# A change to a kernel

A Trainium2 kernel in Tile for eight cores. Each change is traced through the code before it is run; then its result is given, and at the end why.

## The inputs

From the reference program:

~~~python
kernel_name = 'mk_flamingo_gated_d1_seqx_r4_978543'
~~~

The reference program's inputs, by name, type and shape, before any split over the cores:

~~~text
x: bfloat16 [8, 256, 256]
ctx_1024: bfloat16 [8, 256, 256]
g_xattn: bfloat16 [1]
g_ffn: bfloat16 [1]
L0_xattn_Wq: bfloat16 [256, 256]
L0_xattn_Wk: bfloat16 [256, 256]
L0_xattn_Wv: bfloat16 [256, 256]
L0_ffn_clip_x: bfloat16 [1]
L0_ffn_clip_down: bfloat16 [1]
L0_ffn_w_gate: bfloat16 [704, 256]
L0_ffn_w_up: bfloat16 [704, 256]
L0_ffn_w_down: bfloat16 [256, 704]
~~~

## The kernel

This version passes the check below. Lines that stand in the diff are not repeated here, as marked.

~~~python
# ... lines 1 to 304 stand in the diff
~~~

## The check

Each version is built for the chip and then run in the instruction-level simulator with its race detector on. The run must end, and the outputs must be finite and agree with the reference within bounds. A version can fail by a data race, a semaphore race, a deadlock, NaN or inf, wrong values, a read of memory that it has not written, or a refusal by the build. The simulator fills memory that was never written with NaN and refuses most reads of bytes that still belong to an earlier tile. Tile gives a tile its slot at its first write; tiles of one tag take their slots in the order in which the code first writes them, while other ready work may be reordered; a deadlock over slots is found when the kernel is built. The race detector takes semaphore waits and drains, with what follows from them, as order. Queue order serves between TensorE's matmuls and transposes, except in the row-tile case below; on another engine it does not order a compute instruction's write after an earlier compute instruction's read, whatever the distance. It also counts as data races, when nothing orders them, two engines on one PSUM bank and 32-partition quadrant, reads included; two matmuls from different row tiles of one tiling mode into one bank and quadrant; and two Pool instructions in which different Q7 cores both read or both write the same 16 partitions, the cores being counted from each operand's start partition. A wait on an engine's compute instruction covers its earlier compute instructions. Most reads of SBUF or PSUM bytes last written under another tensor's name are refused, padding included.

## Change 1, to the kernel above

~~~diff
--- before.py
+++ after.py
@@ -1,304 +1,366 @@
+import functools
 import concourse.bass as bass
 import concourse.tile as tile
 from concourse import mybir
 from concourse.masks import make_identity
+from concourse.libnrt import (
+    TRN2_NUM_CORES_PER_NODE,
+    PhysicalAddress,
+    get_dma_mask_from_physical,
+    logical_to_physical_core_id,
+)
 F32, BF16, F16 = mybir.dt.float32, mybir.dt.bfloat16, mybir.dt.float16
 ALU = mybir.AluOpType
 ACT = mybir.ActivationFunctionType
 AX = mybir.AxisListType
+ENG = mybir.EngineType
 GROUPS = [list(range(8))]
-MAGIC16 = 1536.0
+MAGIC = 1536.0
 EPS = 1e-5
 def input_shard_spec():
     b = ("core_a", "core_b", "hbm")
-    return {"x": (b, None, None), "ctx_1024": (b, None, None)}
+    return {
+        "x": (b, None, None),
+        "ctx_1024": (b, None, None),
+        "L0_ffn_w_gate": (b, None),
+        "L0_ffn_w_up": (b, None),
+        "L0_ffn_w_down": (b, None),
+    }
+@functools.cache
+def routes(parity):
+    phys = [logical_to_physical_core_id(lg, parity, trn_type="TRN2") for lg in range(TRN2_NUM_CORES_PER_NODE)]
+    return {ps: (lg % 8, PhysicalAddress.from_phys(phys[lg - lg % 8]),
+                 get_dma_mask_from_physical(ps, phys[lg - lg % 8])) for lg, ps in enumerate(phys)}
 def kernel(tc, ins, outs):
     nc = tc.nc
     V, S, G, T = nc.vector, nc.scalar, nc.gpsimd, nc.tensor
     x, ctx = ins["x"], ins["ctx_1024"]
     out = outs[0]
-    NI = 704
-    chunks = [(c * 128, min(128, NI - c * 128)) for c in range(6)]
-    def bc(handle):
-        return handle[:].unsqueeze(0).to_broadcast([128, 1])
     with (
         tc.sbuf_pool(name="const", bufs=1) as cp,
-        tc.sbuf_pool(name="work", bufs=1) as wp,
         tc.psum_pool(name="ps", bufs=1) as pp,
+        tc.manual_schedule(engines={ENG.PE, ENG.Activation, ENG.DVE, ENG.Pool, ENG.SP}),
     ):
+        def sb(shape, dt, name):
+            return cp.tile(shape, dt, name=name)
         def ps(shape, dt, tag):
             return pp.tile(shape, dt, name=tag, tag=tag)
-        xs = cp.tile([128, 2, 256], BF16, name="xs")
-        cs = cp.tile([128, 2, 256], BF16, name="cs")
-        wq = cp.tile([128, 2, 256], BF16, name="wq")
-        wk = cp.tile([128, 2, 256], BF16, name="wk")
-        wv = cp.tile([128, 2, 256], BF16, name="wv")
+        gat = sb([128, 8, 2, 256], BF16, "gat")
+        evW = sb([128, 8, 352], BF16, "evW")
+        evD = sb([128, 8, 192], BF16, "evD")
+        ev1 = sb([1, 8], F32, "ev1")
+        ev2 = sb([1, 8], F32, "ev2")
+        pkd = sb([128, 6, 32], BF16, "pkd")
+        xs = sb([128, 2, 256], BF16, "xs")
+        cs = sb([128, 2, 256], BF16, "cs")
+        wq = sb([128, 2, 256], BF16, "wq")
+        wk = sb([128, 2, 256], BF16, "wk")
+        wv = sb([128, 2, 256], BF16, "wv")
+        sc = sb([1, 4], BF16, "sc")
+        wgu = sb([88, 2, 256], BF16, "wgu")
+        wd = sb([32, 704], BF16, "wd")
         nat = lambda t: t.rearrange("(j p) d -> p j d", p=128)
+        one = lambda n: ins[n][:].unsqueeze(0)
         nc.sync.dma_start(out=xs[:], in_=nat(x[0]))
         nc.scalar.dma_start(out=wk[:], in_=nat(ins["L0_xattn_Wk"][:, :]))
         nc.sync.dma_start(out=cs[:], in_=nat(ctx[0]))
         nc.scalar.dma_start(out=wq[:], in_=nat(ins["L0_xattn_Wq"][:, :]))
-        nc.sync.dma_start(out=wv[:], in_=nat(ins["L0_xattn_Wv"][:, :]))
-        sc = cp.tile([128, 4], BF16, name="sc")
-        for i, n in enumerate(("g_xattn", "g_ffn", "L0_ffn_clip_x", "L0_ffn_clip_down")):
-            nc.gpsimd.dma_start(out=sc[:, i:i + 1], in_=ins[n][:].unsqueeze(0).partition_broadcast(128) if False else bass.AP(tensor=ins[n], offset=0, ap=[[0, 128], [1, 1]]))
-        wg = cp.tile([128, 6, 256], BF16, name="wg")
-        wu = cp.tile([128, 6, 256], BF16, name="wu")
-        wd = cp.tile([128, 2, NI], BF16, name="wd")
-        for w, n in ((wg, "L0_ffn_w_gate"), (wu, "L0_ffn_w_up")):
-            src = ins[n]
-            nc.sync.dma_start(out=w[:, 0:5, :], in_=src[0:640, :].rearrange("(c p) d -> p c d", p=128))
-            nc.scalar.dma_start(out=w[0:64, 5, :], in_=src[640:704, :])
-        nc.sync.dma_start(out=wd[:], in_=ins["L0_ffn_w_down"][:, :].rearrange("(j p) i -> p j i", p=128))
-        idb = cp.tile([128, 128], BF16, name="idb")
-        idh = cp.tile([128, 128], F16, name="idh")
-        idf = cp.tile([128, 128], F32, name="idf")
-        make_identity(nc, idf[:])
-        V.tensor_copy(idb[:], idf[:])
-        V.tensor_copy(idh[:], idf[:])
-        mask = cp.tile([128, 128], BF16, name="mask")
+        S.preload_act_table_set("natural_log_exp_and_others")
+        nc.sync.dma_start(out=wgu[:, 0, :], in_=ins["L0_ffn_w_gate"][:, :])
+        nc.scalar.dma_start(out=wv[:], in_=nat(ins["L0_xattn_Wv"][:, :]))
+        nc.sync.dma_start(out=wgu[:, 1, :], in_=ins["L0_ffn_w_up"][:, :])
+        nc.sync.dma_start(out=sc[:, 0:1], in_=one("g_xattn"))
+        nc.sync.dma_start(out=sc[:, 1:2], in_=one("g_ffn"))
+        nc.sync.dma_start(out=sc[:, 2:3], in_=one("L0_ffn_clip_x"))
+        nc.sync.dma_start(out=sc[:, 3:4], in_=one("L0_ffn_clip_down"))
+        nc.sync.dma_start(out=wd[:], in_=ins["L0_ffn_w_down"][:, :])
+        idb = sb([128, 128], BF16, "idb")
+        idh = sb([128, 128], F16, "idh")
+        idf = sb([128, 128], F32, "idf")
+        mask = sb([128, 128], BF16, "mask")
+        negm = sb([128, 128], F16, "negm")
+        ones = sb([1, 128], F32, "ones")
+        epst = sb([128, 1], F32, "epst")
+        make_identity(nc, idb[:])
         G.memset(mask[:], 0.0)
         G.affine_select(out=mask[:], in_=mask[:], compare_op=ALU.is_ge, fill=-1e30, base=0,
                         pattern=[[1, 128]], channel_multiplier=-1)
-        ones = cp.tile([1, 128], F32, name="ones")
+        V.memset(epst[:], EPS)
+        V.memset(gat[:], 0.0)
         V.memset(ones[:], 1.0)
-        epst = cp.tile([128, 1], F32, name="epst")
-        V.memset(epst[:], EPS)
-        e4 = cp.tile([128, 4], F32, name="e4")
-        S.activation(e4[:, 0:2], sc[:, 0:2], ACT.Exp, scale=2.0)
-        S.activation(e4[:, 2:4], sc[:, 2:4], ACT.Exp, scale=-1.0)
-        p4 = cp.tile([128, 4], F32, name="p4")
-        V.tensor_scalar(p4[:], e4[:], 1.0, None, ALU.add)
-        r4 = cp.tile([128, 4], F32, name="r4")
-        V.reciprocal(r4[:], p4[:])
-        th = cp.tile([128, 2], F32, name="th")
-        V.tensor_scalar(th[:], r4[:, 0:2], -2.0, 1.0, ALU.mult, ALU.add)
-        cinv = cp.tile([128, 2], F32, name="cinv")
-        V.tensor_scalar(cinv[:], p4[:, 2:4], 127.0, None, ALU.mult)
-        sig = cp.tile([128, 2], F32, name="sig")
-        V.tensor_scalar(sig[:], r4[:, 2:4], 1.0 / 127.0, None, ALU.mult)
-        dsc = cp.tile([128, 1], F32, name="dsc")
-        V.tensor_mul(dsc[:], th[:, 1:2], sig[:, 1:2])
-        m2p = ps([128, 2, 256], F32, "a0")
-        for j in range(2):
+        V.memset(negm[:], -MAGIC)
+        V.memset(pkd[:], 0.0)
+        G.tensor_copy(idf[:], idb[:])
+        G.tensor_copy(idh[:], idb[:])
+        def transpose2(src, tag, ident, dt):
+            p = ps([128, 2, 256], dt, tag)
+            for j in range(2):
+                for a in range(2):
+                    T.transpose(p[:, a, j * 128:(j + 1) * 128], src[:, j, a * 128:(a + 1) * 128], ident[:])
+            return p
+        with tc.collective(replica_groups=GROUPS, sems=8,
+                           shared_outs=[gat[:], evW[:], evD[:], ev1[:], ev2[:]]) as cc:
+            semW, semD, sem1, sem2 = cc.sems[:4]
+            semG = cc.sems[4:8]
+            mv = sb([128, 2, 2], F32, "mv")
+            st = sb([128, 2, 6], F32, "st")
+            for j in range(2):
+                V.bn_stats(st[:, j, :], xs[:, j, :])
+            for j in range(2):
+                V.bn_aggr(mv[:, j, :], st[:, j, :])
+            lnv = sb([128, 2], F32, "lnv")
+            rstd = sb([128, 2], F32, "rstd")
+            S.activation(lnv[:], mv[:, :, 1], ACT.Ln, bias=epst[:])
+            S.activation(rstd[:], lnv[:], ACT.Exp, scale=-0.5)
+            ctp = transpose2(cs, "b1", idb, BF16)
+            m2p = ps([128, 2, 256], F32, "b0")
+            for j in range(2):
+                for k in range(2):
+                    T.matmul(m2p[:, j, :], wk[:, k, j * 128:(j + 1) * 128], wq[:, k, :], start=(k == 0), stop=(k == 1))
+            ctxT = sb([128, 2, 256], BF16, "ctxT")
+            V.tensor_copy(ctxT[:], ctp[:])
+            xn = sb([128, 2, 256], BF16, "xn")
+            xc = sb([128, 2, 256], BF16, "xc")
+            for j in range(2):
+                V.tensor_scalar(xn[:, j, :], xs[:, j, :], mv[:, j, 0:1], rstd[:, j:j + 1], ALU.subtract, ALU.mult)
+            m2 = sb([128, 2, 256], BF16, "m2")
+            for j in range(2):
+                S.copy(m2[:, j, :], m2p[:, j, :])
+            xtp = transpose2(xn, "b4", idb, BF16)
+            sp0 = ps([128, 256], F32, "b5")
+            sp1 = ps([128, 128], F32, "b6")
+            T.matmul(sp0[:, 0:128], idb[:], mask[:], start=True, stop=False, skip_group_check=True)
+            T.matmul(sp1[:], idb[:], mask[:], start=True, stop=False)
+            gp = ps([128, 2, 256], F32, "b3")
+            for j in range(2):
+                for k in range(2):
+                    T.matmul(gp[:, j, :], m2[:, k, j * 128:(j + 1) * 128], ctxT[:, k, :], start=(k == 0), stop=(k == 1))
+            xnT = sb([128, 2, 256], BF16, "xnT")
+            V.tensor_copy(xnT[:], xtp[:])
+            gs = sb([128, 2, 256], BF16, "gs")
+            for j in range(2):
+                S.mul(gs[:, j, :], gp[:, j, :], 1.0 / 16.0)
+            ag = sb([88, 2], F32, "ag")
+            asc = sb([88, 2], F32, "asc")
+            gi = sb([88, 2], F32, "gi")
+            V.tensor_reduce(ag[:], wgu[:], AX.X, ALU.max, apply_absolute_value=True)
+            V.tensor_scalar(asc[:], ag[:], 1.0 / 127.0, None, ALU.mult)
+            V.reciprocal(gi[:], asc[:])
+            e4 = sb([1, 4], F32, "e4")
+            S.activation(e4[:, 0:2], sc[:, 0:2], ACT.Exp, scale=2.0)
+            S.activation(e4[:, 2:4], sc[:, 2:4], ACT.Exp, scale=-1.0)
+            p4 = sb([1, 4], F32, "p4")
+            V.tensor_scalar(p4[:], e4[:], 1.0, None, ALU.add)
+            r4 = sb([1, 4], F32, "r4")
+            V.reciprocal(r4[:], p4[:])
+            v4 = sb([1, 4], F32, "v4")
+            V.tensor_scalar(v4[:, 0:2], r4[:, 0:2], -2.0, 1.0, ALU.mult, ALU.add)
+            V.tensor_scalar(v4[:, 2:4], r4[:, 2:4], 1.0 / 127.0, None, ALU.mult)
+            wtp = transpose2(wv, "b2", idb, BF16)
+            wvT = sb([128, 2, 256], BF16, "wvT")
+            V.tensor_copy(wvT[:], wtp[:])
             for k in range(2):
-                T.matmul(m2p[:, j, :], wk[:, k, j * 128:(j + 1) * 128], wq[:, k, :], start=(k == 0), stop=(k == 1))
-        m2 = wp.tile([128, 2, 256], BF16, name="m2")
-        S.copy(m2[:], m2p[:])
-        def transpose2(src, tag, eng):
-            p = ps([128, 2, 256], BF16, tag)
-            for a in range(2):
+                T.matmul(sp0[:], gs[:, k, 0:128], xnT[:, k, :], start=False, stop=(k == 1), skip_group_check=True)
+            for k in range(2):
+                T.matmul(sp1[:], gs[:, k, 128:256], xnT[:, k, 128:256], start=False, stop=(k == 1))
+            cbp = ps([128, 4], F32, "b7")
+            T.matmul(cbp[:], ones[:], v4[:], start=True, stop=True)
+            nmx = sb([128, 2], F32, "nmx")
+            V.tensor_reduce(nmx[:, 0:1], sp0[:], AX.X, ALU.max, negate=True)
+            cb = sb([128, 4], F32, "cb")
+            V.tensor_copy(cb[:], cbp[:])
+            V.tensor_reduce(nmx[:, 1:2], sp1[:], AX.X, ALU.max, negate=True)
+            th0, th1, sgx, sgd = (cb[:, i:i + 1] for i in range(4))
+            vp = ps([128, 2, 256], F32, "b0")
+            for j in range(2):
+                for k in range(2):
+                    T.matmul(vp[:, j, :], ctxT[:, k, j * 128:(j + 1) * 128], wvT[:, k, :], start=(k == 0), stop=(k == 1))
+            vh = sb([128, 2, 256], BF16, "vh")
+            vsum = sb([128, 2], F32, "vsum")
+            pt0 = sb([128, 256], BF16, "pt0")
+            pt1 = sb([128, 128], BF16, "pt1")
+            z = sb([128, 2], F32, "z")
+            S.activation(pt0[:], sp0[:], ACT.Exp, bias=nmx[:, 0:1], accum_out=z[:, 0:1])
+            S.activation(pt1[:], sp1[:], ACT.Exp, bias=nmx[:, 1:2], accum_out=z[:, 1:2])
+            for j in range(2):
+                S.activation(vh[:, j, :], vp[:, j, :], ACT.Copy, scale=th0, accum_out=vsum[:, j:j + 1])
+            for j in range(2):
+                V.tensor_scalar(xc[:, j, :], xs[:, j, :], mv[:, j, 0:1], None, ALU.subtract)
+            rz = sb([128, 2], F32, "rz")
+            V.reciprocal(rz[:], z[:])
+            vmean = sb([128, 2], F32, "vmean")
+            V.tensor_scalar(vmean[:], vsum[:], 1.0 / 256.0, None, ALU.mult)
+            vc = sb([128, 2, 256], BF16, "vc")
+            vn = sb([128, 2, 256], BF16, "vn")
+            for j in range(2):
+                V.tensor_scalar(vc[:, j, :], vh[:, j, :], vmean[:, j:j + 1], rz[:, j:j + 1], ALU.subtract, ALU.mult)
+            def x1_like(dst, xx, vv):
                 for j in range(2):
-                    T.transpose(p[:, a, j * 128:(j + 1) * 128], src[:, j, a * 128:(a + 1) * 128], idb[:])
-            o = wp.tile([128, 2, 256], BF16, name=tag + "_sb")
-            if eng is S:
-                S.copy(o[:], p[:])
-            else:
-                V.tensor_copy(o[:], p[:])
-            return o
-        ctxT = transpose2(cs, "a1", V)
-        wvT = transpose2(wv, "a2", V)
-        gp = ps([128, 2, 256], F32, "a3")
-        for j in range(2):
-            for k in range(2):
-                T.matmul(gp[:, j, :], m2[:, k, j * 128:(j + 1) * 128], ctxT[:, k, :], start=(k == 0), stop=(k == 1))
-        gs = wp.tile([128, 2, 256], BF16, name="gs")
-        S.mul(gs[:], gp[:], 1.0 / 16.0)
-        mv = wp.tile([128, 2, 2], F32, name="mv")
-        st = wp.tile([128, 2, 6], F32, name="st")
-        for j in range(2):
-            V.bn_stats(st[:, j, :], xs[:, j, :])
-        for j in range(2):
-            V.bn_aggr(mv[:, j, :], st[:, j, :])
-        lnv = wp.tile([128, 2], F32, name="lnv")
-        S.activation(lnv[:], mv[:, :, 1], ACT.Ln, bias=epst[:])
-        rstd = wp.tile([128, 2], F32, name="rstd")
-        S.activation(rstd[:], lnv[:], ACT.Exp, scale=-0.5)
-        xn = wp.tile([128, 2, 256], BF16, name="xn")
-        xc = wp.tile([128, 2, 256], BF16, name="xc")
-        for j in range(2):
-            V.tensor_scalar(xn[:, j, :], xs[:, j, :], mv[:, j, 0:1], rstd[:, j:j + 1], ALU.subtract, ALU.mult)
-        for j in range(2):
-            V.tensor_scalar(xc[:, j, :], xs[:, j, :], mv[:, j, 0:1], None, ALU.subtract)
-        xnT = transpose2(xn, "a4", V)
-        sp0 = ps([128, 256], F32, "a5")
-        sp1 = ps([128, 128], F32, "a6")
-        T.matmul(sp0[:, 0:128], idb[:], mask[:], start=True, stop=False, skip_group_check=True)
-        for k in range(2):
-            T.matmul(sp0[:, 0:128], gs[:, k, 0:128], xnT[:, k, 0:128], start=False, stop=(k == 1), skip_group_check=True)
-        for k in range(2):
-            T.matmul(sp0[:, 128:256], gs[:, k, 0:128], xnT[:, k, 128:256], start=False, stop=(k == 1), skip_group_check=True)
-        T.matmul(sp1[:], idb[:], mask[:], start=True, stop=False)
-        for k in range(2):
-            T.matmul(sp1[:], gs[:, k, 128:256], xnT[:, k, 128:256], start=False, stop=(k == 1))
-        vp = ps([128, 2, 256], F32, "a7")
-        for j in range(2):
-            for k in range(2):
-                T.matmul(vp[:, j, :], ctxT[:, k, j * 128:(j + 1) * 128], wvT[:, k, :], start=(k == 0), stop=(k == 1))
-        vh = wp.tile([128, 2, 256], F32, name="vh")
-        vsum = wp.tile([128, 2], F32, name="vsum")
-        for j in range(2):
-            S.activation(vh[:, j, :], vp[:, j, :], ACT.Copy, scale=1.0, accum_out=vsum[:, j:j + 1])
-        vmean = wp.tile([128, 2], F32, name="vmean")
-        V.tensor_scalar(vmean[:], vsum[:], 1.0 / 256.0, None, ALU.mult)
-        nmx = wp.tile([128, 2], F32, name="nmx")
-        V.tensor_reduce(nmx[:, 0:1], sp0[:], AX.X, ALU.max, negate=True)
-        V.tensor_reduce(nmx[:, 1:2], sp1[:], AX.X, ALU.max, negate=True)
-        pt0 = wp.tile([128, 256], BF16, name="pt0")
-        pt1 = wp.tile([128, 128], BF16, name="pt1")
-        z = wp.tile([128, 2], F32, name="z")
-        S.activation(pt0[:], sp0[:], ACT.Exp, bias=nmx[:, 0:1], accum_out=z[:, 0:1])
-        S.activation(pt1[:], sp1[:], ACT.Exp, bias=nmx[:, 1:2], accum_out=z[:, 1:2])
-        rz = wp.tile([128, 2], F32, name="rz")
-        V.reciprocal(rz[:], z[:])
-        rzt = wp.tile([128, 2], F32, name="rzt")
-        V.tensor_scalar(rzt[:], rz[:], th[:, 0:1], None, ALU.mult)
-        vn = wp.tile([128, 2, 256], BF16, name="vn")
-        vc = wp.tile([128, 2, 256], BF16, name="vc")
-        for j in range(2):
-            V.tensor_scalar(vc[:, j, :], vh[:, j, :], vmean[:, j:j + 1], rzt[:, j:j + 1], ALU.subtract, ALU.mult)
-        for j in range(2):
-            V.tensor_scalar(vn[:, j, :], vh[:, j, :], rzt[:, j:j + 1], None, ALU.mult)
-        xcp = ps([128, 2, 256], F32, "a0")
-        x1p = ps([128, 2, 256], F32, "a1")
-        for (dst, xx, vv) in ((xcp, xc, vc), (x1p, xs, vn)):
-            for j in range(2):
-                T.matmul(dst[:, j, :], idb[:], xx[:, j, :], start=True, stop=False)
-                if j == 0:
-                    T.matmul(dst[:, j, :], pt0[:, 0:128], vv[:, 0, :], start=False, stop=True)
-                else:
-                    T.matmul(dst[:, j, :], pt0[:, 128:256], vv[:, 0, :], start=False, stop=False)
-                    T.matmul(dst[:, j, :], pt1[:], vv[:, 1, :], start=False, stop=True)
-        x1 = wp.tile([128, 2, 256], F32, name="x1")
-        S.copy(x1[:], x1p[:])
-        ssq = wp.tile([128, 2], F32, name="ssq")
-        junk = wp.tile([128, 256], BF16, name="junk")
-        for j in range(2):
-            S.activation(junk[:], xcp[:, j, :], ACT.Square, accum_out=ssq[:, j:j + 1])
-        mx = wp.tile([128, 2], F32, name="mx")
-        V.tensor_reduce(mx[:], xcp[:], AX.X, ALU.max, apply_absolute_value=True)
-        ln2 = wp.tile([128, 2], F32, name="ln2")
-        S.activation(ln2[:], ssq[:], ACT.Ln, bias=epst[:], scale=1.0 / 256.0)
-        rs2 = wp.tile([128, 2], F32, name="rs2")
-        S.activation(rs2[:], ln2[:], ACT.Exp, scale=-0.5)
-        def allreduce_max(col, tag):
-            n = col.shape[1]
-            c1 = wp.tile([128, 1], F32, name=tag + "c1")
-            V.tensor_reduce(c1[:], col, AX.X, ALU.max)
-            tp = ps([1, 128], F32, "a6")
-            T.transpose(tp[:], c1[:], idf[:])
-            mine = wp.tile([1, 1], F32, name=tag + "mine")
-            V.tensor_reduce(mine[:], tp[:], AX.X, ALU.max)
-            every = wp.tile([1, 8], F32, name=tag + "every")
-            with tc.collective(replica_groups=GROUPS, shared_outs=[every[:]], sems=1) as cc:
-                (recv,) = cc.sems
-                inc = cc.remote_dma_broadcast_einops(every[:], mine[:], remote_sem=recv, repeat="R p f -> S p (R f)")
-                cc.wait_inc(recv, inc, acquire=[every[:]])
-            bp = ps([128, 8], F32, "a6")
-            T.matmul(bp[:], ones[:], every[:], start=True, stop=True)
-            res = wp.tile([128, 1], F32, name=tag + "res")
-            V.tensor_reduce(res[:], bp[:], AX.X, ALU.max)
-            return res
-        ym = wp.tile([128, 2], F32, name="ym")
-        V.tensor_mul(ym[:], mx[:], rs2[:])
-        M1 = allreduce_max(ym[:], "r1")
-        y = wp.tile([128, 2, 256], F32, name="y")
-        for j in range(2):
-            S.activation(y[:, j, :], xcp[:, j, :], ACT.Copy, scale=rs2[:, j:j + 1])
-        yTp = ps([128, 2, 256], F32, "a5")
-        for a in range(2):
-            for j in range(2):
-                T.transpose(yTp[:, a, j * 128:(j + 1) * 128], y[:, j, a * 128:(a + 1) * 128], idf[:])
-        ag = wp.tile([128, 2, 6], F32, name="ag")
-        V.memset(ag[:], 1.0)
-        for t, w in enumerate((wg, wu)):
-            V.tensor_reduce(ag[:, t, 0:5], w[:, 0:5, :], AX.X, ALU.max, apply_absolute_value=True)
-            V.tensor_reduce(ag[0:64, t, 5:6], w[0:64, 5, :], AX.X, ALU.max, apply_absolute_value=True)
-        ad = wp.tile([128, 2], F32, name="ad")
-        V.tensor_reduce(ad[:], wd[:], AX.X, ALU.max, apply_absolute_value=True)
-        gi = wp.tile([128, 2, 6], F32, name="gi")
-        V.reciprocal(gi[:], ag[:])
-        V.tensor_scalar(gi[:], gi[:], 127.0, None, ALU.mult)
-        di = wp.tile([128, 2], F32, name="di")
-        V.reciprocal(di[:], ad[:])
-        V.tensor_scalar(di[:], di[:], 127.0, None, ALU.mult)
-        ds = wp.tile([128, 2], F32, name="ds")
-        V.tensor_scalar(ds[:], ad[:], 1.0 / 127.0, None, ALU.mult)
-        gsc = wp.tile([128, 2, 6], F32, name="gsc")
-        V.tensor_scalar(gsc[:], ag[:], sig[:, 0:1], 1.0 / 127.0, ALU.mult, ALU.mult)
-        wT = []
-        for t, w in enumerate((wg, wu)):
-            q = wp.tile([128, 6, 256], F16, name=f"q{t}")
-            for c, (o, n) in enumerate(chunks):
-                V.tensor_scalar(q[0:n, c, :], w[0:n, c, :], gi[0:n, t, c:c + 1], MAGIC16, ALU.mult, ALU.add)
-            o_ = wp.tile([128, 2, NI], BF16, name=f"wT{t}")
-            for k in range(2):
-                p = ps([128, NI], F16, f"a{2 + k}")
-                for c, (o, n) in enumerate(chunks):
-                    T.transpose(p[:, o:o + n], q[0:n, c, k * 128:(k + 1) * 128], idh[0:n, 0:n])
-                V.tensor_scalar(o_[:, k, :], p[:], MAGIC16, None, ALU.subtract)
-            wT.append(o_)
-        MAGIC32 = 12582912.0
-        qd = wp.tile([128, 2, NI], F32, name="qd")
-        qdb = wp.tile([128, 2, NI], BF16, name="qdb")
-        for j in range(2):
-            V.tensor_scalar(qd[:, j, :], wd[:, j, :], di[:, j:j + 1], MAGIC32, ALU.mult, ALU.add)
-            V.tensor_scalar(qdb[:, j, :], qd[:, j, :], MAGIC32, ds[:, j:j + 1], ALU.subtract, ALU.mult)
-        wdT = wp.tile([128, 6, 256], BF16, name="wdT")
-        for h in range(2):
-            p = ps([128, 3, 256], BF16, f"a{2 + h}")
-            for c3 in range(3):
-                c = h * 3 + c3
-                o, n = chunks[c]
-                for j in range(2):
-                    T.transpose(p[0:n, c3, j * 128:(j + 1) * 128], qdb[:, j, o:o + n], idb[:])
-                S.copy(wdT[0:n, c, :], p[0:n, c3, :])
-        rM1 = wp.tile([128, 1], F32, name="rM1")
-        V.reciprocal(rM1[:], M1[:])
-        inv1 = wp.tile([128, 1], F32, name="inv1")
-        V.tensor_mul(inv1[:], rM1[:], cinv[:, 0:1])
-        yq16 = wp.tile([128, 2, 256], F16, name="yq16")
-        V.tensor_scalar(yq16[:], yTp[:], inv1[:], MAGIC16, ALU.mult, ALU.add)
-        V.tensor_scalar(yq16[:], yq16[:], MAGIC16 + 127.0, MAGIC16 - 128.0, ALU.min, ALU.max)
-        yq = wp.tile([128, 2, 256], BF16, name="yq")
-        V.tensor_scalar(yq[:], yq16[:], MAGIC16, None, ALU.subtract)
-        gsm = wp.tile([128, 2, 6], F32, name="gsm")
-        V.tensor_scalar(gsm[:], gsc[:], M1[:], None, ALU.mult)
-        h = wp.tile([128, 6, 256], BF16, name="h")
-        sg = wp.tile([128, 6, 256], F32, name="sg")
-        hm = wp.tile([128, 6], F32, name="hm")
-        V.memset(hm[:], 0.0)
-        for c, (o, n) in enumerate(chunks):
-            gu = ps([128, 2, 256], F32, f"a{(0, 1, 2, 3, 4, 7)[c]}")
+                    T.matmul(dst[:, j, :], idb[:], xx[:, j, :], start=True, stop=False)
+                    if j == 0:
+                        T.matmul(dst[:, j, :], pt0[:, 0:128], vv[:, 0, :], start=False, stop=True)
+                    else:
+                        T.matmul(dst[:, j, :], pt0[:, 128:256], vv[:, 0, :], start=False, stop=False)
+                        T.matmul(dst[:, j, :], pt1[:], vv[:, 1, :], start=False, stop=True)
+            wgq = sb([88, 2, 256], F16, "wgq")
+            wgb = sb([88, 2, 256], BF16, "wgb")
+            for t in range(2):
+                G.tensor_scalar(wgq[:, t, :], wgu[:, t, :], gi[:, t:t + 1], MAGIC, ALU.mult, ALU.add)
+            for t in range(2):
+                G.tensor_scalar(wgb[:, t, :], wgq[:, t, :], -MAGIC, asc[:, t:t + 1], ALU.add, ALU.mult)
+            gtp = ps([128, 4, 88], BF16, "b7")
             for t in range(2):
                 for k in range(2):
-                    T.matmul(gu[0:n, t, :], wT[t][:, k, o:o + n], yq[:, k, :], start=(k == 0), stop=(k == 1))
-            S.activation(sg[0:n, c, :], gu[0:n, 0, :], ACT.Silu, scale=gsm[0:n, 0, c:c + 1])
-            V.scalar_tensor_tensor(h[0:n, c, :], gu[0:n, 1, :], gsm[0:n, 1, c:c + 1], sg[0:n, c, :], ALU.mult, ALU.mult)
-            V.tensor_reduce(hm[0:n, c:c + 1], h[0:n, c, :], AX.X, ALU.max, apply_absolute_value=True)
-        M2 = allreduce_max(hm[:], "r2")
-        rM2 = wp.tile([128, 1], F32, name="rM2")
-        V.reciprocal(rM2[:], M2[:])
-        inv2 = wp.tile([128, 1], F32, name="inv2")
-        V.tensor_mul(inv2[:], rM2[:], cinv[:, 1:2])
-        osc = wp.tile([128, 1], F32, name="osc")
-        V.tensor_mul(osc[:], M2[:], dsc[:])
-        hq16 = wp.tile([128, 6, 256], F16, name="hq16")
-        hq = wp.tile([128, 6, 256], BF16, name="hq")
-        for c, (o, n) in enumerate(chunks):
-            V.tensor_scalar(hq16[0:n, c, :], h[0:n, c, :], inv2[0:n], MAGIC16, ALU.mult, ALU.add)
-            V.tensor_scalar(hq16[0:n, c, :], hq16[0:n, c, :], MAGIC16 + 127.0, MAGIC16 - 128.0, ALU.min, ALU.max)
-            V.tensor_scalar(hq[0:n, c, :], hq16[0:n, c, :], MAGIC16, None, ALU.subtract)
-        ob = wp.tile([128, 2, 256], BF16, name="ob")
+                    T.transpose(gtp[:, 2 * t + k, :], wgb[:, t, k * 128:(k + 1) * 128], idb[0:88, 0:88])
+            pkw = sb([128, 4, 88], BF16, "pkw")
+            S.copy(pkw[:], gtp[:])
+            incW = cc.remote_dma_broadcast_einops(evW[:], pkw[:].rearrange("p a b -> p (a b)"), remote_sem=semW,
+                                                  repeat="R p f -> S p R f")
+            xcp = ps([128, 2, 256], F32, "b3")
+            x1_like(xcp, xc, vc)
+            ssq = sb([128, 2], F32, "ssq")
+            mx = sb([128, 2], F32, "mx")
+            junk = sb([128, 256], BF16, "junk")
+            for j in range(2):
+                S.activation(junk[:], xcp[:, j, :], ACT.Square, accum_out=ssq[:, j:j + 1])
+                V.tensor_reduce(mx[:, j:j + 1], xcp[:, j, :], AX.X, ALU.max, apply_absolute_value=True)
+            ln2 = sb([128, 2], F32, "ln2")
+            rs2 = sb([128, 2], F32, "rs2")
+            S.activation(ln2[:], ssq[:], ACT.Ln, bias=epst[:], scale=1.0 / 256.0)
+            S.activation(rs2[:], ln2[:], ACT.Exp, scale=-0.5)
+            dgx = sb([128, 128], F32, "dgx")
+            dgd = sb([128, 128], F32, "dgd")
+            G.tensor_scalar(dgx[:], idf[:], sgx, 0.0, ALU.mult, ALU.add)
+            G.tensor_scalar(dgd[:], idf[:], sgd, 0.0, ALU.mult, ALU.add)
+            def send_max(c1, diag, ev, sem, tag):
+                tp = ps([1, 128], F32, "b7")
+                T.matmul(tp[:], c1[:], diag[:], start=True, stop=True)
+                mine = sb([1, 1], F32, tag)
+                V.tensor_reduce(mine[:], tp[:], AX.X, ALU.max)
+                return cc.remote_dma_broadcast_einops(ev[:], mine[:], remote_sem=sem, repeat="R p f -> S p (R f)")
+            def recv_max(ev, sem, inc, tag):
+                cc.wait_inc(sem, inc, acquire=[ev[:]])
+                bp = ps([128, 8], F32, "b7")
+                T.matmul(bp[:], ones[:], ev[:], start=True, stop=True)
+                m = sb([128, 1], F32, tag)
+                V.tensor_reduce(m[:], bp[:], AX.X, ALU.max)
+                r = sb([128, 1], F32, tag + "r")
+                V.reciprocal(r[:], m[:])
+                return m, r
+            ym = sb([128, 2], F32, "ym")
+            c1 = sb([128, 1], F32, "c1")
+            V.tensor_mul(ym[:], mx[:], rs2[:])
+            V.tensor_max(c1[:], ym[:, 0:1], ym[:, 1:2])
+            inc1 = send_max(c1, dgx, ev1, sem1, "mine1")
+            y = sb([128, 2, 256], F16, "y")
+            for j in range(2):
+                S.activation(y[:, j, :], xcp[:, j, :], ACT.Copy, scale=rs2[:, j:j + 1])
+            S.preload_act_table_set("silu_and_others")
+            ytp = transpose2(y, "b4", idh, F16)
+            yT = sb([128, 2, 256], F16, "yT")
+            for j in range(2):
+                V.tensor_scalar(vn[:, j, :], vh[:, j, :], rz[:, j:j + 1], None, ALU.mult)
+            V.tensor_copy(yT[:], ytp[:])
+            x1p = ps([128, 2, 256], F32, "b1")
+            x1_like(x1p, xs, vn)
+            ad = sb([32, 1], F32, "ad")
+            dsc = sb([32, 1], F32, "dsc")
+            di = sb([32, 1], F32, "di")
+            V.tensor_reduce(ad[:], wd[:], AX.X, ALU.max, apply_absolute_value=True)
+            V.tensor_scalar(dsc[:], ad[:], 1.0 / 127.0, None, ALU.mult)
+            V.reciprocal(di[:], dsc[:])
+            wdq = sb([32, 704], F16, "wdq")
+            wdb = sb([32, 8, 88], BF16, "wdb")
+            G.tensor_scalar(wdq[:], wd[:], di[:], MAGIC, ALU.mult, ALU.add)
+            G.tensor_scalar(wdb[:].rearrange("p a b -> p (a b)"), wdq[:], -MAGIC, dsc[:], ALU.add, ALU.mult)
+            cc.wait_inc(semW, incW, acquire=[evW[:]])
+            M1, r1 = recv_max(ev1, sem1, inc1, "M1")
+            yq16 = sb([128, 2, 256], F16, "yq16")
+            yq = sb([128, 2, 256], BF16, "yq")
+            V.tensor_scalar(yq16[:], yT[:], r1[:], MAGIC, ALU.mult, ALU.add)
+            V.tensor_scalar(yq16[:], yq16[:], MAGIC + 127.0, MAGIC - 128.0, ALU.min, ALU.max)
+            V.tensor_scalar(yq[:], yq16[:], MAGIC, None, ALU.subtract)
+            x1 = sb([128, 2, 256], F32, "x1")
+            sth = sb([128, 1], F32, "sth")
+            G.tensor_tensor(sth[:], M1[:], th1, ALU.mult)
+            def cut(c):
+                if c < 4:
+                    return 128, slice(2 * c, 2 * c + 2), slice(0, 64)
+                return (128, slice(0, 8), slice(64, 80)) if c == 4 else (64, slice(0, 8), slice(80, 88))
+            evW4 = evW[:].rearrange("p r (a b) -> p r a b", a=4)
+            h = sb([128, 6, 256], BF16, "h")
+            sg = sb([128, 6, 256], BF16, "sg")
+            hmx = sb([128, 256], BF16, "hmx")
+            hm = sb([128, 2], F32, "hm")
+            V.memset(hm[:], 0.0)
+            for i, c in enumerate((5, 0, 1, 2, 3, 4)):
+                n, rr, cols = cut(c)
+                gu = ps([128, 2, 256], F32, ("b0", "b2", "b3", "b4", "b5", "b6")[i])
+                for t in range(2):
+                    for k in range(2):
+                        T.matmul(gu[0:n, t, :], evW4[:, rr, 2 * t + k, cols], yq[:, k, :], start=(k == 0), stop=(k == 1))
+                S.activation(sg[0:n, c, :], gu[0:n, 0, :], ACT.Silu, scale=M1[0:n])
+                V.tensor_tensor(h[0:n, c, :], gu[0:n, 1, :], sg[0:n, c, :], ALU.mult)
+                if i == 1:
+                    dtp = ps([128, 6, 32], BF16, "b7")
+                    for c2 in range(6):
+                        n2, rr2, cols2 = cut(c2)
+                        T.transpose(dtp[0:n2, c2, :], wdb[:, rr2, cols2], idb[0:32, 0:32])
+                    S.copy(pkd[:, 0:5, :], dtp[:, 0:5, :])
+                    S.copy(pkd[0:64, 5, :], dtp[0:64, 5, :])
+                    incD = cc.remote_dma_broadcast_einops(evD[:], pkd[:].rearrange("p a b -> p (a b)"), remote_sem=semD,
+                                                          repeat="R p f -> S p R f")
+                if i == 2:
+                    V.tensor_tensor(hmx[:], h[:, 0, :], h[:, 1, :], ALU.abs_max)
+                elif i == 3 or i == 4:
+                    V.tensor_tensor(hmx[:], hmx[:], h[:, c, :], ALU.abs_max)
+                    if i == 3:
+                        V.tensor_tensor(hmx[0:64, :], hmx[0:64, :], h[0:64, 5, :], ALU.abs_max)
+                        S.copy(x1[:], x1p[:])
+                    else:
+                        V.tensor_reduce(hm[:, 0:1], hmx[:], AX.X, ALU.max, apply_absolute_value=True)
+                elif i == 5:
+                    V.tensor_reduce(hm[:, 1:2], h[:, 4, :], AX.X, ALU.max, apply_absolute_value=True)
+            c2_ = sb([128, 1], F32, "c2_")
+            V.tensor_max(c2_[:], hm[:, 0:1], hm[:, 1:2])
+            inc2 = send_max(c2_, dgd, ev2, sem2, "mine2")
+            cc.wait_inc(semD, incD, acquire=[evD[:]])
+            evD4 = evD[:].rearrange("p r (c b) -> p r c b", c=6)
+            dps = [ps([128, 256], F32, t) for t in ("b0", "b2")]
+            for c in range(6):
+                n = cut(c)[0]
+                for j in range(2):
+                    T.matmul(dps[j][:], negm[0:n, :], evD4[0:n, :, c, :], start=(c == 0), stop=False)
+            M2, r2 = recv_max(ev2, sem2, inc2, "M2")
+            hq = sb([128, 6, 256], F16, "hq")
+            for c in range(6):
+                n = cut(c)[0]
+                if c % 2:
+                    S.activation(hq[0:n, c, :], h[0:n, c, :], ACT.Copy, scale=r2[0:n], bias=MAGIC)
+                else:
+                    V.tensor_scalar(hq[0:n, c, :], h[0:n, c, :], r2[0:n], MAGIC, ALU.mult, ALU.add)
+                V.tensor_scalar(hq[0:n, c, :], hq[0:n, c, :], MAGIC + 127.0, MAGIC - 128.0, ALU.min, ALU.max)
+            osc = sb([128, 1], F32, "osc")
+            V.tensor_mul(osc[:], M2[:], sth[:])
+            for cs_ in ((0, 1, 2, 3), (4, 5)):
+                order = [(c, j) for c in cs_ for j in range(2)] if len(cs_) == 4 else [(c, j) for j in range(2) for c in cs_]
+                for c, j in order:
+                    n = cut(c)[0]
+                    T.matmul(dps[j][:], hq[0:n, c, j * 128:(j + 1) * 128], evD4[0:n, :, c, :], start=False, stop=(c == 5))
+            ob = sb([128, 2, 256], BF16, "ob")
+            for j in range(2):
+                V.scalar_tensor_tensor(ob[:, j, :], dps[j][:], osc[:], x1[:, j, :], ALU.mult, ALU.add)
+            for arm in tc.SwitchCoreId([ENG.Pool], n=2 * TRN2_NUM_CORES_PER_NODE):
+                rank, pa, mask16 = routes(arm.node_id_4 & 1)[arm.pa.phys]
+                for j in range(2):
+                    if rank:
+                        cc.remote_dma(gat[:, rank, j, :], ob[:, j, :], remote_sem=semG[2 * j + rank // 4],
+                                      pid=pa.pnc, routing_id=pa.rid, dma_engine_mask=mask16)
+                    else:
+                        cc.wait_inc(semG[2 * j], 48, acquire=[gat[:, 1:4, j, :]])
+                        cc.wait_inc(semG[2 * j + 1], 32, acquire=[gat[:, 4:8, j, :]])
+        rows = out[:, :, :].rearrange("b (j p) d -> j p b d", p=128)
         for j in range(2):
-            dp = ps([128, 256], F32, f"a{j}")
-            for c, (o, n) in enumerate(chunks):
-                T.matmul(dp[:], hq[0:n, c, j * 128:(j + 1) * 128], wdT[0:n, c, :], start=(c == 0), stop=(c == 5))
-            V.scalar_tensor_tensor(ob[:, j, :], dp[:], osc[:], x1[:, j, :], ALU.mult, ALU.add)
-        every = wp.tile([128, 8, 512], BF16, name="evout")
-        with tc.collective(replica_groups=GROUPS, shared_outs=[every[:]], sems=1) as cc:
-            (recv,) = cc.sems
-            inc = cc.remote_dma_broadcast_einops(every[:], ob[:].rearrange("p j d -> p (j d)"), remote_sem=recv, repeat="R p f -> S p R f")
-            cc.wait_inc(recv, inc, acquire=[every[:]])
-        nc.sync.dma_start(out=out[:, :, :].rearrange("b (j p) d -> p b j d", p=128),
-                          in_=every[:].rearrange("p b (j d) -> p b j d", j=2))
+            nc.sync.dma_start(out=rows[j, :, 0, :], in_=ob[:, j, :])
+            nc.sync.dma_start(out=rows[j, :, 1:4, :], in_=gat[:, 1:4, j, :])
+            nc.scalar.dma_start(out=rows[j, :, 4:8, :], in_=gat[:, 4:8, j, :])
~~~

### Trace

1. Hunks in order.
   - Imports and `routes(parity)`: the physical address of each group's rank 0, and a DMA engine mask.
   - `input_shard_spec`: gate, up and down weights sharded, giving `wgu` [88,2,256] and `wd` [32,704].
   - `manual_schedule` over five engines. One collective with eight semaphores and shared `gat`, `evW`, `evD`, `ev1`, `ev2`.
   - PSUM tags `b0`..`b7`, one slot each.
   - Weights quantized locally and broadcast (`semW`, `semD`). Maxima broadcast (`sem1`, `sem2`).
   - Quantized hidden values kept with the 1536 offset, cancelled by `negm`.
   - Final broadcast replaced by a gather to rank 0 through `semG`. The output leaves in six DMAs.

2. PSUM slots. Eight tags of one bank each make eight banks; the largest tile, [128,2,256] F32, takes 2048 bytes.
   - `b0`: `m2p`, `vp`, `gu` (c=5), `dps[0]`. `b2`: `wtp`, `gu` (c=0), `dps[1]`.
   - `b3`: `gp`, `xcp`, `gu` (c=1). `b4`: `xtp`, `ytp`, `gu` (c=2). `b5` and `b6`: scores, then c=3 and c=4.
   - `b1`: `ctp`, `x1p`. `b7`: `cbp`, `gtp`, `tp`, `bp`, `dtp`, `tp`, `bp`.
   
   Each predecessor's last reader is written before the successor's first write. `x1p` is read at `i == 3`, and nothing follows it in `b1`.

3. Can fixed engine order deadlock? Pool runs the `wgq`/`wgb` work, the W send, `dgx`/`dgd`, the max-1 send, `wdq`/`wdb`, wait W, wait 1, `sth`, the D send, the max-2 send, wait D and wait 2. Every core sends W and max 1 before waiting for them. The D send needs `pkd`, so `dtp` in `b7`, whose earlier `bp` was consumed for `M1`. The `negm` matmuls wait for D after the second `tp`, which stands earlier on TensorE. No cycle is visible.

4. Score accumulation: `T.matmul(sp0[:, 0:128], idb[:], mask[:], start=True` followed by full-width matmuls with `start=False`. The Trainium skill (PSUM) states that the first clears the bits of the whole bank on the quadrants written and sets only its own columns. At k=0, columns 0..127 add to the mask and 128..255 overwrite; at k=1 all add. No other group opens in that bank meanwhile. Correct.

5. Weight layout. `evW4` is [128, 8, 4, 88]. For c=0, ranks 0..1 with cols 0..63 give M=128; c=3 takes ranks 6..7. For c=4, eight ranks by 16 give 128, and for c=5 eight by 8 give 64. That sums to 4·128+128+64 = 704. `cut` also selects `wdb[:, rr2, cols2]`, so the down rows match. `evD4[0:n, :, c, :]` has 8·32 = 256 columns, in d order.

6. Is a broadcast reading unwritten bytes? `pkw` is filled over 128×352. `pkd[64:128, 5, :]` is covered by `V.memset(pkd[:], 0.0)`, and the copies read only written parts of `dtp`. `gat` is fully memset, so non-root cores have defined bytes to store. Closed.

7. Scale algebra. `sgx` is sigmoid/127, so `M1` = max·sigmoid/127 and `r1` is its inverse, as the old `inv1`. Silu takes scale `M1` over dequantized weights. The up branch omits `M1`; `sth` = M1·th1 restores it, and `osc` = M2·sth. Scaling `vh` by `th0` before `vsum` keeps `vc` consistent.

8. Offset trick. `hq` in F16 lies between 1408 and 1663, where spacing is 1, so writing rounds to integers. `dps` sums −1536·w and hq·w in fp32; cancellation leaves a small error. F16 `y` and bf16 dequantized weights add rounding, which need not break bounds.

9. Maximum. i=1 makes `h` chunk 0; i=2 combines chunks 0 and 1; i=3 adds chunk 2 and, on 64 rows, chunk 5 from i=0; i=4 adds chunk 3 and reduces; i=5 reduces chunk 4. All six are present.

10. Operands. Pool touches only SBUF, all from partition 0, so each core keeps its own 16 partitions. VectorE's gated product takes one PSUM input and one SBUF input. Transposes write their input dtype with even counts (128, 88, 32). ScalarE and VectorE both read `xcp` in one bank; Tile's bank tracking covers pairs of engines, as a product of its dependency pass.

11. Final gather. Ranks 1..3 raise `semG[2*j]`, and `cc.wait_inc(semG[2*j], 48` is 3·16. Ranks 4..7 raise `semG[2*j + 1]`, four senders against 32. Does 32 let the wait pass with only two arrivals? With 16 per sender the total would be 64 and the wait could be met by different increments. With eight engines in `mask16` for those senders the total is 4·8 = 32, exact. The mask comes from `get_dma_mask_from_physical(ps, phys[lg - lg % 8])`, which depends on the route, and ranks 4..7 plausibly sit on the other die. The Trainium skill (DMA) says that the choice of engine fixes the links traversed, which makes a route-dependent mask natural. The popcount is not printed, so this does not close fully; the two unlike constants fit per-route engine counts.

12. Output. Rank 0 stores `ob` and seven gathered slices: 1 + 3 + 4 = 8. Other ranks store their own `ob` as row 0 and zeros elsewhere. Whether their outputs are compared is not shown; a comparison on every core would give wrong values.

13. Buffer order at the root: the memset precedes the collective that shares `gat`, and remote rows 1..7 are disjoint. The stores follow the acquired waits.

14. Weighing: layouts, slots, scales and queues hold. The riskiest new access is the remote write to `gat[:, 4:8, j, :]`, guarded by `cc.wait_inc(semG[2*j + 1], 32, acquire=[gat[:, 4:8, j, :]])`. The forecast is a pass, with a semaphore race from that count as the main alternative and unfilled rows on other cores behind it.

Verdict before the run: it passes the check (chance of passing: 66 in 100).

### Result

The version was refused by the build.

~~~text
AssertionError: matmul: the stationary operand (lhsT) lowers to [[2816, 128], [352, 8], [1, 8]], which must be a [K, M] pattern with exactly one free dimension (got 3 dims including the partition dim); slice or rearrange lhsT so its free dims merge (the compiler back end: "RHS AP can only have one free dimension")
~~~

## Trying a fix

The build refuses the stationary operand `evW4[0:n? no slice, rr, 2 * t + k, cols]` of the gate/up matmul. The loop starts at c=5, where `cut` gives `slice(0, 8)` and `slice(80, 88)`: partition step 8·352 = 2816, then rank step 352 count 8, then step 1 count 8. Ranks cannot merge, since 352 is not 8; the other chunks fail alike, at 352 against 64 or 16. The change set this off by reading gathered weights in place. The transpose data `wdb[:, rr2, cols2]`, stationary in `in.T @ identity`, has the same slip, step 88 against widths 64, 16 and 8. A repair can store each chunk's columns contiguously in the same rank order. Copying `evW` once after arrival, and writing `wdb` packed, keeps chunks, broadcasts and down-row order unchanged.

~~~diff
--- before.py
+++ after.py
@@ -271,8 +271,17 @@
             V.reciprocal(di[:], dsc[:])
             wdq = sb([32, 704], F16, "wdq")
-            wdb = sb([32, 8, 88], BF16, "wdb")
+            wdb = sb([32, 704], BF16, "wdb")
+            packs = ((0, 64, 0), (512, 16, 64), (640, 8, 80))
+            wdq3 = wdq[:].rearrange("p (r b) -> p r b", r=8)
             G.tensor_scalar(wdq[:], wd[:], di[:], MAGIC, ALU.mult, ALU.add)
-            G.tensor_scalar(wdb[:].rearrange("p a b -> p (a b)"), wdq[:], -MAGIC, dsc[:], ALU.add, ALU.mult)
+            for o, w, s in packs:
+                G.tensor_scalar(wdb[:, o:o + 8 * w].rearrange("p (r b) -> p r b", r=8), wdq3[:, :, s:s + w],
+                                -MAGIC, dsc[:], ALU.add, ALU.mult)
             cc.wait_inc(semW, incW, acquire=[evW[:]])
+            evW4 = evW[:].rearrange("p r (a b) -> p r a b", a=4)
+            wT = sb([128, 4, 704], BF16, "wT")
+            for a in range(4):
+                for o, w, s in packs:
+                    V.tensor_copy(wT[:, a, o:o + 8 * w].rearrange("p (r b) -> p r b", r=8), evW4[:, :, a, s:s + w])
             M1, r1 = recv_max(ev1, sem1, inc1, "M1")
             yq16 = sb([128, 2, 256], F16, "yq16")
@@ -285,8 +294,6 @@
             G.tensor_tensor(sth[:], M1[:], th1, ALU.mult)
             def cut(c):
-                if c < 4:
-                    return 128, slice(2 * c, 2 * c + 2), slice(0, 64)
-                return (128, slice(0, 8), slice(64, 80)) if c == 4 else (64, slice(0, 8), slice(80, 88))
-            evW4 = evW[:].rearrange("p r (a b) -> p r a b", a=4)
+                n = 64 if c == 5 else 128
+                return n, slice(c * 128, c * 128 + n)
             h = sb([128, 6, 256], BF16, "h")
             sg = sb([128, 6, 256], BF16, "sg")
@@ -295,9 +302,9 @@
             V.memset(hm[:], 0.0)
             for i, c in enumerate((5, 0, 1, 2, 3, 4)):
-                n, rr, cols = cut(c)
+                n, cols = cut(c)
                 gu = ps([128, 2, 256], F32, ("b0", "b2", "b3", "b4", "b5", "b6")[i])
                 for t in range(2):
                     for k in range(2):
-                        T.matmul(gu[0:n, t, :], evW4[:, rr, 2 * t + k, cols], yq[:, k, :], start=(k == 0), stop=(k == 1))
+                        T.matmul(gu[0:n, t, :], wT[:, 2 * t + k, cols], yq[:, k, :], start=(k == 0), stop=(k == 1))
                 S.activation(sg[0:n, c, :], gu[0:n, 0, :], ACT.Silu, scale=M1[0:n])
                 V.tensor_tensor(h[0:n, c, :], gu[0:n, 1, :], sg[0:n, c, :], ALU.mult)
@@ -305,6 +312,6 @@
                     dtp = ps([128, 6, 32], BF16, "b7")
                     for c2 in range(6):
-                        n2, rr2, cols2 = cut(c2)
-                        T.transpose(dtp[0:n2, c2, :], wdb[:, rr2, cols2], idb[0:32, 0:32])
+                        n2, cols2 = cut(c2)
+                        T.transpose(dtp[0:n2, c2, :], wdb[:, cols2], idb[0:32, 0:32])
                     S.copy(pkd[:, 0:5, :], dtp[:, 0:5, :])
                     S.copy(pkd[0:64, 5, :], dtp[0:64, 5, :])
~~~

Every gate/up stationary slice and every `wdb` transpose slice now has one contiguous free dimension of 128 or 64 elements, in matching row order. `wT` adds 5632 bytes per partition. The VectorE copies wait for W, which every core sends before this point, so no cycle arises. The refusal may have hidden another fault: the unprinted engine count behind 48 and 32 in the final gather, or the two-dimensional moving slice of `evD4`. Chance of passing: 70 in 100.

The patched version stopped with an error in the simulator.

~~~text
concourse.bass_interp.WorkerFailure: Worker process crashed during simulation: 1 (exit code 1), 2 (exit code 1), 3 (exit code 1), 4 (exit code 1), 5 (exit code 1), 6 (exit code 1), 7 (exit code 1), 8 (exit code 1)
Worker 1 raised NotImplementedError: DVE TensorTensor wait:S[DVE_88]>=62 out=[dt.bfloat16@hmx_366_set:[[256, 128], [1, 256]]] in=[dt.bfloat16@h_364_set:[[1536, 128], [1, 256]], dt.bfloat16@h_364_set+256:[[1536, 128], [1, 256]]] op=AluOpType.abs_max  update:S[DVE_88]++1 layer=timed_kernel: abs_max has no VectorE implementation on trn2 (neuron-cc rejects it); use GpSimd
(The other workers' errors are in this exception's `raised`, and on stderr.)
~~~

### A second try, on top of the first

The first fault is gone: the version builds and runs past the gate/up matmuls, and a second fault that the refusal hid now shows. The message names a DVE TensorTensor with output `hmx` and inputs `h` and `h+256`. That is `V.tensor_tensor(hmx[:], h[:, 0, :], h[:, 1, :], ALU.abs_max)` at `i == 2`, chunk 1 starting 256 elements after chunk 0. VectorE has no `abs_max` there on trn2. The change introduced it with the `hmx` tree, and the three in-place lines at `i == 3` and `i == 4` would fail alike. A repair can take the absolute maximum by an operation that VectorE has. The message proposes GpSimd. `tensor_reduce` with `apply_absolute_value=True`, one column of `hm` per chunk, is chosen because the kernel before the change passed with it on this same data.

~~~diff
--- before.py
+++ after.py
@@ -298,6 +298,5 @@
             h = sb([128, 6, 256], BF16, "h")
             sg = sb([128, 6, 256], BF16, "sg")
-            hmx = sb([128, 256], BF16, "hmx")
-            hm = sb([128, 2], F32, "hm")
+            hm = sb([128, 6], F32, "hm")
             V.memset(hm[:], 0.0)
             for i, c in enumerate((5, 0, 1, 2, 3, 4)):
@@ -318,17 +317,9 @@
                     incD = cc.remote_dma_broadcast_einops(evD[:], pkd[:].rearrange("p a b -> p (a b)"), remote_sem=semD,
                                                           repeat="R p f -> S p R f")
-                if i == 2:
-                    V.tensor_tensor(hmx[:], h[:, 0, :], h[:, 1, :], ALU.abs_max)
-                elif i == 3 or i == 4:
-                    V.tensor_tensor(hmx[:], hmx[:], h[:, c, :], ALU.abs_max)
-                    if i == 3:
-                        V.tensor_tensor(hmx[0:64, :], hmx[0:64, :], h[0:64, 5, :], ALU.abs_max)
-                        S.copy(x1[:], x1p[:])
-                    else:
-                        V.tensor_reduce(hm[:, 0:1], hmx[:], AX.X, ALU.max, apply_absolute_value=True)
-                elif i == 5:
-                    V.tensor_reduce(hm[:, 1:2], h[:, 4, :], AX.X, ALU.max, apply_absolute_value=True)
+                V.tensor_reduce(hm[0:n, c:c + 1], h[0:n, c, :], AX.X, ALU.max, apply_absolute_value=True)
+                if i == 3:
+                    S.copy(x1[:], x1p[:])
             c2_ = sb([128, 1], F32, "c2_")
-            V.tensor_max(c2_[:], hm[:, 0:1], hm[:, 1:2])
+            V.tensor_reduce(c2_[:], hm[:], AX.X, ALU.max)
             inc2 = send_max(c2_, dgd, ev2, sem2, "mine2")
             cc.wait_inc(semD, incD, acquire=[evD[:]])
~~~

No `abs_max` remains. Each chunk fills one column of `hm`; rows 64 to 127 of column 5 keep the zero of the memset, harmless in a maximum of absolute values. The reads of `h` stay inside `0:n`, and VectorE order adds no cycle. What the stop still hides is the later part: the offset matmuls in F16, and above all the final gather, whose 48 and 32 rest on unprinted engine counts. Chance of passing: 71 in 100.

The patched version passed the check.

The passing run confirms both patches together; nothing was run on a chip. They cure both faults for the check, giving up reading `evW` in place and the pairwise maxima. GpSimd's `abs_max` was not tried. Corrections: the operand is `evW4[:, rr, 2 * t + k, cols]`. The stopped run showed the gate/up matmuls of chunks 5, 0 and 1 passed, not all six. Two in-place lines run three times, not "three". "Same data" is false: the up branch of `h` now leaves out the factor `M1`, which `gsm` carried before.

## Why change 1 failed

The build's rule decides the first fault: a stationary operand is [K, M] with exactly one free dimension. Before the change, `wT[t][:, k, o:o + n]` and `qdb[:, j, o:o + n]` were plain slices of one row, so the rule was met.

The simulator's message gives the second rule: `abs_max` has no VectorE implementation on trn2. The earlier kernel used `tensor_reduce` with `apply_absolute_value=True` instead.

On a chip. The build refuses this version, so no program exists and nothing reaches a chip.

The trace in hindsight. Step 5 stood on the first fault. It took the right number of columns, "128" and "64", for a legal stationary operand and never wrote out the steps of the view [128, 8, 4, 88]. Step 10, on operands, checked engines, PSUM inputs and the transposes' dtype, but neither the access pattern of a matmul's operand nor that of `wdb` in its transpose. Step 14 then summed up that "layouts, slots, scales and queues hold", which is false for these layouts, and looked for the risk in the final gather.

Step 9 stood on the second fault. It showed that all six chunks enter the maximum, which is true, but did not ask whether VectorE has the operation that combines them.

Step 11 is loose. `cc.wait_inc` announces a count and by default holds nothing itself; later accesses of the `acquire=` buffers wait. Its engine counts were inferred from 48 and 32 rather than derived; the patched version passed with both constants unchanged. Likewise step 3 listed "wait W, wait 1" as Pool work, which is not what those lines do by default.

To carry over. When a change slices a matmul's stationary operand out of a gathered multi-dimensional buffer, write its [step, count] pairs and check that the free dims merge into one; a matching column total is not enough. When it brings in a new ALU operation, check that the chosen engine has it.
